# A change to a kernel

A Trainium2 kernel in raw Bass. Each change is traced through the code before it is run; then its result is given, and at the end why.

## The inputs

From the reference program:

~~~python
kernel_name = 'mk_gnn_resnorm_d2_gnn_r32_673f43'
_drawn_inputs = setup_inputs
def setup_inputs(seed: int=0):
    np.random.seed(seed)
    _w = jnp.asarray
    def _rec_inputs():
        import jax
        import jax.numpy as jnp
        _gk = jax.random.key(seed)
        x = 0.5001 + 0.2887 * jax.random.normal(jax.random.fold_in(_gk, 1), (3125, 128), jnp.float32)
        _s = jax.random.randint(jax.random.fold_in(_gk, 2), (50000,), 0, 3125, jnp.int32)
        _d = jax.random.randint(jax.random.fold_in(_gk, 3), (50000,), 0, 3125, jnp.int32)
        _loop = jnp.arange(3125, dtype=jnp.int32)
        src = jnp.concatenate([_s, _d, _loop])
        dst = jnp.concatenate([_d, _s, _loop])
        _o = jnp.argsort(dst, stable=True)
        src = src[_o]
        dst = dst[_o]
        edge_type_9 = jax.random.randint(jax.random.fold_in(_gk, 12), (103125,), 0, 9, jnp.int32)
        return (x, src, dst, edge_type_9)
    x, src, dst, edge_type_9 = _rec_inputs()
    def _L0_gnn_setup():
        import jax, jax.numpy as jnp
        import numpy as np
        N_NODES = 50000
        HIDDEN = 128
        N_REL = 9
        N_LAYERS = 3
        N_EDGES = 18750
        key = jax.random.key(seed)
        k1, k2, k3, k4, k5 = jax.random.split(key, 5)
        edge_index = jax.random.randint(k1, (2, N_EDGES), 0, N_NODES, dtype=jnp.int64 if jax.config.jax_enable_x64 else jnp.int32)
        edge_type = jax.random.randint(k2, (N_EDGES,), 0, N_REL, dtype=edge_index.dtype)
        embeddings = jax.random.uniform(k3, (N_NODES, HIDDEN), dtype=jnp.float32)
        weights = jax.random.uniform(k4, (N_LAYERS, N_REL, HIDDEN, HIDDEN), dtype=jnp.float32)
        biases = jax.random.uniform(k5, (N_LAYERS, N_REL, HIDDEN), dtype=jnp.float32)
        return {'edge_index': edge_index, 'edge_type': edge_type, 'embeddings': embeddings, 'weights': weights, 'biases': biases}
    _L0_gnn_all = _L0_gnn_setup()
    _L0_gnn_in = {k: v for k, v in _L0_gnn_all.items() if k in ('weights', 'biases')}
    del _L0_gnn_all
    def _L1_gnn_setup():
        import jax, jax.numpy as jnp
        import numpy as np
        N_NODES = 1250
        N_EDGES = 20000
        D_FEAT = 128
        key = jax.random.key(seed)
        k1, k2, k3, k4 = jax.random.split(key, 4)
        x = jax.random.normal(k1, (N_NODES, D_FEAT), dtype=jnp.float32)
        beta = jax.random.uniform(k2, (1,), dtype=jnp.float32)
        row = jax.random.randint(k3, (N_EDGES,), 0, N_NODES)
        col = (row + 1 + jax.random.randint(k4, (N_EDGES,), 0, N_NODES - 1)) % N_NODES
        edge_index = jnp.stack([row, col]).astype(jnp.int64)
        return {'x': x, 'beta': beta, 'edge_index': edge_index}
    _L1_gnn_all = _L1_gnn_setup()
    _L1_gnn_in = {k: v for k, v in _L1_gnn_all.items() if k in ('beta',)}
    del _L1_gnn_all
    return {'x': x, 'src': src, 'dst': dst, 'edge_type_9': edge_type_9, 'L0_gnn_weights': _L0_gnn_in['weights'], 'L0_gnn_biases': _L0_gnn_in['biases'], 'L1_gnn_beta': _L1_gnn_in['beta']}
def setup_inputs(seed=0):
    import zlib
    import numpy as np
    out = dict(_drawn_inputs(seed))
    spreads = {}
    factors = {}
    for name, (base, spread) in spreads.items():
        noise = np.random.default_rng([zlib.crc32(name.encode()), seed]).standard_normal(out[name].shape)
        drawn = base * np.exp(spread * noise) if base else spread * noise
        out[name] = jnp.asarray(drawn.astype(out[name].dtype))
    for name, factor in factors.items():
        out[name] = (out[name] * factor).astype(out[name].dtype)
    return out
~~~

## The kernel

This version passes the check below. Parts that the changes do not touch are left out, as marked.

~~~python
from contextlib import ExitStack
import concourse.bass as bass
from concourse import mybir
F32 = mybir.dt.float32
BF16 = mybir.dt.bfloat16
F16 = mybir.dt.float16
I32 = mybir.dt.int32
I16 = mybir.dt.int16
ALU = mybir.AluOpType
ACT = mybir.ActivationFunctionType
AX = mybir.AxisListType
P = 128
U = 8
HALF = 4
RB = 102
GR = 62
BODY = 24
PAIRS = 8
SLOTS = 4
BIG = 1.0e30
EPS = 1e-05
X0 = 6
KR = 28
KS = 14
ROW_BIT = 15
DIGIT = 11
def gnn_program(nc, x, src, dst, edge_type, weights, biases, beta, out):
    N, D = x.shape
    E = src.shape[0]
    L, R = weights.shape[0], weights.shape[1]
    NB = -(-N // P)
    NP = NB * P
    LAST = N - (NB - 1) * P
    RF = R * D
    ET = -(-E // (P * U)) * U
    FULL = E // ET
    REST = E - FULL * ET
    assert D == P and FULL == P - 1
    MB = -(-N // RB)
    NK = MB + 1
    PAD_ROW = MB * RB
    NT = -(-((E + MB * (P - 1)) // P) // BODY) * BODY
    TURNS = NT // BODY
    KW = NT + BODY
    GT = -(-E // P)
    LAP = MB - 1
    ROUNDS = GT // GR
    assert GT + LAP <= NT and ROUNDS * GR == GT and GR >= LAP + BODY and NT % PAIRS == 0 and PAIRS % SLOTS == 0
    SLOT_SHIFT = 16
    SLOT_MUL = -(-(1 << SLOT_SHIFT) // GR)
    assert GT * SLOT_MUL < 1 << 24 and all(t * SLOT_MUL >> SLOT_SHIFT == t // GR for t in range(GT))
    HN = -(-MB // SLOTS)
    TC = -(-NT // P)
    PW = P + 32
    SLO = [max(0, P * c - 32) for c in range(TC)]
    SHI = [min(GT, P * c + P) for c in range(TC)]
    assert LAP <= 32
    CP = 304
    EP = ET - CP
    HW = NT // 2
    ROW_SHIFT = 19
    ROW_MUL = -(-(1 << ROW_SHIFT) // RB)
    BLOCK_SHIFT = 10
    NINTH_SHIFT = 13
    NINTH_MUL = -(-(1 << NINTH_SHIFT) // R)
    JB = 5
    JOINT_MUL = -(-(1 << BLOCK_SHIFT) // JB)
    assert PAD_ROW * ROW_MUL < 1 << 24 and all(n * ROW_MUL >> ROW_SHIFT == n // RB for n in range(PAD_ROW + 1))
    assert all(n * NINTH_MUL >> NINTH_SHIFT == n // R for n in range(P % R * (R * NP // P) + P))
    assert all(b * JOINT_MUL >> BLOCK_SHIFT == b // JB for b in range(NB))
    assert CP <= REST and EP % KR == 0 and KR % KS == 0 and HW <= 512 and NT <= 1 << DIGIT
    assert BODY % PAIRS == 0 and BODY % U == 0 and U == 2 * SLOTS and ET <= KW and NT % SLOTS == 0
    assert R * NP < 1 << ROW_BIT and RB <= P and ROW_BIT + 7 <= 2 * DIGIT and NB % JB == 0 and PAD_ROW <= NP
    G3 = 3 * D
    XC = RF // G3
    XU = 5
    XB = 3
    XQ = NB * XC
    assert NB % XU == 0 and RF % G3 == 0
    XN = NB // XU
    BANKS = -(-NP // 512)
    assert BANKS == 7
    WIDTH = [min(512, NP - 512 * c) for c in range(BANKS)]
    CG = NB // JB
    CW = JB * RB
    assert CG <= 8 - XB and CW <= 512 and SLOTS * D <= 512
    CB = 10
    CR = 5
    CTURNS = -(-NT // CB)
    CQ = CTURNS * CB
    assert (L - 1) * TURNS < CTURNS < L * TURNS and CB % CR == 0 and CQ + CR < KW
    PARTS = [[] for _ in range(BODY)]
    for n in range(CG * CB):
        PARTS[n * BODY // (CG * CB)].append((n // CG, n % CG))
    BL = 3
    SC = BL * P
    CHUNKS = -(-NB // BL)
    SB = [min(BL, NB - BL * c) for c in range(CHUNKS)]
    SR = [min(P, MB * RB - P * (BL * c + n - 1)) for c, n in enumerate(SB)]
    SW = [P * (n - 1) + w for n, w in zip(SB, SR)]
    SK = CHUNKS * NB
    JL = 5
    SLICES = SK // JL
    VW = D + 1
    assert NB % JL == 0 and SC <= 512 and BL * VW <= 512 and SR[-1] >= LAST
    assert all(w == P for w in SR[:-1]) and SB[-1] == 1
    TO_TURN, TO_TOP, TO_SHIFT, LEAD = 2, 3, 5, NB + 7
    TO_PV, TO_OUT = LEAD + 2, LEAD + 4
    RING = 38
    assert RING >= TO_PV + 2
    table = nc.dram_tensor("scattered_edges", (P * NT, 1), I32, kind="Internal").ap()
    xt = nc.dram_tensor("x_of_type", (R * NP, D), F32, kind="Internal").ap()
    counts = nc.dram_tensor("edge_counts", (NB, P, NP), F32, kind="Internal").ap()
    absent = nc.dram_tensor("edge_absent", (NB, P, NP), BF16, kind="Internal").ap()
    with ExitStack() as ctx:
        def sb(name, shape, dt=F32):
            return ctx.enter_context(nc.sbuf_tensor(name, shape, dt))
        def sem(name):
            return ctx.enter_context(nc.semaphore(name))
# ... lines 120 to 128 left out
        iota_w = sb("iota_w", [P, RB])
        steps_down = sb("steps_down", [P, CG * P], F16)
        x0st = sb("x0st", [P, X0 - 2, 3 * D])
        arrays = sb("arrays", [P, 9, KW])
        gix, b7, tab = (arrays[:, n, :].bitcast(I32) for n in (0, 2, 3))
        rowf, wide, blk, key1, key2 = (arrays[:, n, :] for n in (1, 4, 5, 6, 7))
        blkt = arrays[:, 8, :].bitcast(I32)
        endcol = sb("endcol", [P, 1])
        ends = sb("ends", [P, MB], I32)
        betab = sb("betab", [P, 1])
        big = sb("big", [P, 1])
# ... lines 140 to 149 left out
        REGION = 26900
        region = sb("region", [P, REGION])
        used = [0]
        def part(words, dt=F32):
            a = region[:, used[0]:used[0] + words]
            used[0] += words
            assert used[0] <= REGION, used[0]
            return a if dt == F32 else a.bitcast(dt)
        eq = part(NK * ET // 2, BF16).rearrange("p (b t) -> p b t", b=NK)
        cum = part(NK * ET // 2, I16).rearrange("p (b t) -> p b t", b=NK)
        pay = part(CP * 2, I32).rearrange("p (t w) -> p t w", w=2)
        iota_s = part(NT // 2, F16)
        used[0] = MB * D
        cols = part(EP * 4)
        oh_q = part(KR * P, F16).rearrange("p (u d q) -> p u d q", u=KR, d=2)
        oh_s = part(KR * NT // 2, F16).rearrange("p (u s) -> p u s", u=KR)
        hot_q = part(KR * P // 2, F16).rearrange("p (u q) -> p u q", u=KR)
        pick = part(TC * PW).rearrange("p (c g) -> p c g", c=TC)
        wordt = part(TC * P)
        assert used[0] <= NK * ET
        keyb = blk[:, 0:ET // 2].bitcast(BF16)
        pos, posi, word = key1[:, 0:ET], blkt[:, 0:ET], key2[:, 0:ET].bitcast(I32)
        most = max(CP, EP)
        tmps = (blk[:, 0:most], wide[:, 0:most], rowf[:, 0:most], tab[:, 0:most].bitcast(F32))
        srci, dsti, typei = key1[:, 0:ET].bitcast(I32), key2[:, 0:ET].bitcast(I32), b7[:, 0:ET]
        used[0] = 0
        hn = part(MB * D)
        grow = part(GR * D)
        xst = part(XU * RF).rearrange("p (u w) -> p u w", u=XU)
        gpair = xst.rearrange("p u w -> p (u w)")[:, 0:NT].bitcast(I32)
        cl = part(CR * CG * P // 2, F16).rearrange("p (u w) -> p u w", u=CR)
        cr = part(CR * CW // 2, F16).rearrange("p (u w) -> p u w", u=CR)
        stage = part(NB * RB)
        mkst = part(NB * RB // 2, BF16)
        used[0] = 0
        unit = part(NP).rearrange("p (b d) -> p b d", b=NB)
        hA = part(NP)
        ring = part(RING * SC).rearrange("p (u w) -> p u w", u=RING)
        mk = part(3 * JL * SC // 2, BF16).rearrange("p (u j w) -> p u j w", u=3, j=JL)
        run = part(2 * SC).rearrange("p (u w) -> p u w", u=2)
        shift = part(2 * SC).rearrange("p (u w) -> p u w", u=2)
        spread = part(SC)
        ct = arrays[:, :, :].rearrange("p a w -> p (a w)")[:, 0:3 * JL * SC].rearrange("p (u j w) -> p u j w", u=3, j=JL)
        fin = wsb[:, :, :].rearrange("p r d -> p (r d)")[:, 0:NP].rearrange("p (b d) -> p b d", b=NB)
        ltri = oh[:, 0, :]
        shiftw = oh[:, 1, :]
        spots = x0st[:, :, :].rearrange("p u w -> p (u w)").bitcast(I32)
        slot_at, tile_due = spots[:, 0:NT], spots[:, NT:NT + NT // SLOTS]
        spare = oh[:, 2:8, :].rearrange("p u d -> p (u d)")
        x0 = [x0st[:, q, :] for q in range(X0 - 2)] + [spare[:, 0:G3], spare[:, G3:2 * G3]]
        iota_r = iota_w[:, 0:RB]
        ps = ctx.enter_context(nc.psum_tensor("ps", [P, 8, 512], F32))
        lane_r = ps[:, 5, 0:RB]
        lane_h = ps[:, 5, RB:RB + CG * P // 2].bitcast(F16)
        assert RB + CG * P // 2 <= 512
        s_edges = sem("s_edges")
        s_const = sem("s_const")
# ... lines 207 to 236 left out
        s_co = sem("s_co")
        s_ct = sem("s_ct")
        s_cz = sem("s_cz")
        s_cc = sem("s_cc")
        s_cm = sem("s_cm")
        s_cst = sem("s_cst")
        s_pl = sem("s_pl")
        s_un = sem("s_un")
# ... lines 245 to 263 left out
        block = ctx.enter_context(nc.Block())
        def values_of(eng, a, k, most, n, least=0):
            return nc.values_load_multi_w_load_instructions(
                a[0:1, bass.ds(k * n, n)], engines=[eng.engine], min_val=least, max_val=most)[1]
        def sums_at(k):
            return nc.values_load_multi_w_load_instructions(
                blkt[0:1, bass.ds(k * SLOTS, SLOTS)], engines=[mybir.EngineType.DVE], min_val=0, max_val=(MB - 1) * D,
                skip_runtime_bounds_check_because="blkt holds D times a group from 0 to MB - 1, made in this program")[1]
        def slots_at(k):
            return nc.values_load_multi_w_load_instructions(
                slot_at[0:1, bass.ds(k * PAIRS, PAIRS)], engines=[mybir.EngineType.PE], min_val=0, max_val=(GR - 1) * D,
                skip_runtime_bounds_check_because="slot_at holds D times a tile's number modulo GR, made in this program")[1]
        def reg_wait(eng, s, value):
            eng.wait_ge(s, value)
            eng.nop(nofuse=True)
        @block.vector
        def _(dve):
            steps = [0]
            def step(ins, mark=None):
                steps[0] += 1
                ins.then_inc(s_d, 1)
                dve.wait_ge(s_d, steps[0])
                if mark:
                    marks[mark] = steps[0]
# ... lines 288 to 343 left out
                def term(b):
                    nc_.scalar_tensor_tensor(out=tmps[b % 3][:, 0:n], in0=cum[:, b, lo:lo + n],
                                             scalar=off[:, b:b + 1], in1=eq[:, b, lo:lo + n],
                                             op0=ALU.add, op1=ALU.mult).then_inc(s_d, 1)
                    steps[0] += 1
# ... lines 349 to 390 left out
            def halves(n):
                return slice(n * HW, (n + 1) * HW)
            def plan(k):
# ... lines 394 to 423 left out
                else:
                    c = k - 13
                    w = min(P, NT - P * c)
                    nc_.tensor_scalar(pick[0:w, c, 0:SHI[c] - SLO[c]], iota_s[0:w, SLO[c]:SHI[c]], tilecol[0:w, c:c + 1],
                                      None, ALU.is_equal)
            MIDWAY = range(8, 8 + 2 * (13 + TC), 2)
            for t in range(EP):
                k = t % KR
                q, c = (cols[:, 4 * t + n:4 * t + n + 1] for n in range(2))
                if t >= KR and t % KS == 0:
                    dve.wait_ge(s_put, (t - KR) // KS + 1)
                nc_.tensor_scalar(hot_q[:, k, :], iota_s[:, 0:P], q, None, ALU.is_equal).then_inc(s_hot, 1)
                nc_.tensor_scalar(oh_s[:, k, :], iota_s, c, None, ALU.is_equal).then_inc(s_cell, 1)
                if t % 8 == 4 and t // 8 in MIDWAY:
                    plan(MIDWAY.index(t // 8))
            step(nc_.memset(hn[0:RB, :], 0.0))
# ... lines 440 to 449 left out
            def load_lanes(l):
                dve.wait_ge(s_ln, 1 + l)
            def one_hot(t):
                ins = nc_.tensor_scalar(oh[:, t % U, 0:RB], iota_r, rowf[:, t % NT:t % NT + 1], None, ALU.is_equal)
                if t % SLOTS == SLOTS - 1:
                    ins.then_inc(s_oh, 1)
            def cell_hots(q):
                nc_.tensor_scalar(cl[:, q % CR, :], lane_h, key1[:, q:q + 1], None, ALU.is_equal)
                nc_.tensor_scalar(cr[:, q % CR, :], lane_h[:, 0:CW], key2[:, q:q + 1], None, ALU.is_equal).then_inc(s_co, 1)
            dve.wait_ge(s_srt, 16)
            g, v, w = gpair[:, 0:NT], blk[:, 0:NT].bitcast(I32), tab[:, 0:NT]
# ... lines 461 to 471 left out
            step(nc_.tensor_scalar(g, g, (1 << ROW_BIT) - 1, None, ALU.bitwise_and))
            step(nc_.tensor_scalar(g, g, float(R * NP - 1), None, ALU.min))
            nc_.tensor_copy(rowf[:, NT:KW], rowf[:, 0:BODY])
            step(nc_.tensor_scalar(v, g, 7, None, ALU.arith_shift_right))
            step(nc_.tensor_scalar(w, g, P - 1, None, ALU.bitwise_and))
# ... lines 477 to 485 left out
            step(nc_.scalar_tensor_tensor(out=key2[:, 0:NT], in0=v, scalar=float(RB), in1=rowf[:, 0:NT],
                                          op0=ALU.mult, op1=ALU.add))
            step(nc_.tensor_scalar(wide[:, 0:NT], rowf[:, 0:NT], 0.0, 10000.0, ALU.min, ALU.mult))
            step(nc_.tensor_tensor(key2[:, 0:NT], key2[:, 0:NT], wide[:, 0:NT], ALU.add))
            step(nc_.tensor_scalar(wide[:, 0:NT], rowf[:, 0:NT], RB - 0.5, 10000.0, ALU.is_gt, ALU.mult))
            step(nc_.tensor_tensor(key2[:, 0:NT], key2[:, 0:NT], wide[:, 0:NT], ALU.add))
            nc_.memset(key2[:, NT:KW], -10000.0)
            nc_.memset(key1[:, NT:KW], 0.0)
            step(nc_.tensor_scalar(v, node, P - 1, None, ALU.bitwise_and))
            step(nc_.scalar_tensor_tensor(out=key1[:, 0:NT], in0=w, scalar=float(P), in1=v,
                                          op0=ALU.mult, op1=ALU.add))
            load_lanes(0)
            for q in range(CR - 1):
                cell_hots(q)
            def take_tiles(l, i, cells):
                first = NT * l
                for u in range(BODY):
                    n, t = divmod(u, SLOTS)
                    if t == 0:
                        bs = sums_at(i * (BODY // SLOTS) + n)
                        dve.wait_ge(s_used, (first + i * BODY + u) // SLOTS + 1)
                    one_hot(first + i * BODY + u + U)
                    for q, c in PARTS[u]:
                        if cells and c == 1:
                            dve.wait_ge(s_ct, i * CB + (CB * TURNS * l + q + 1))
                            cell_hots(i * CB + (CB * TURNS * l + q + CR - 1))
                    dve.wait_ge(s_add, i * BODY + (first + u + 2 * SLOTS))
                    h = hn[0:RB, bass.ds(bs[t], D)]
                    nc_.tensor_tensor(h, h, ps[0:RB, 6 + n % 2, t * D:(t + 1) * D], ALU.add).then_inc(s_add, 1)
            def take_turned(l, n, relu):
                lo, hi = SLOTS * n * RB, min(SLOTS * n + SLOTS, MB) * RB
                dve.wait_ge(s_tn, HN * (l - 1) + n + 1)
                if relu:
                    nc_.tensor_scalar(hB[:, lo:hi], ps[:, 5 + n % XB, 0:hi - lo], 0.0, None, ALU.max).then_inc(s_feat, 1)
                else:
                    nc_.tensor_copy(hB[:, lo:hi], ps[:, 5 + n % XB, 0:hi - lo]).then_inc(s_feat, 1)
            for l in range(L):
                if l:
                    for n in range(HN):
                        take_turned(l, n, True)
                    for q in range(XQ):
                        b, c, u = q // XC, q % XC, q // XC % XU
                        if c == 0 and XN * (l - 1) + b // XU:
                            dve.wait_ge(s_xd[u], 16 * (XN * (l - 1) + b // XU))
                        dve.wait_ge(s_xm, XQ * (l - 1) + q + 1)
                        nc_.tensor_tensor(xst[:, u, c * G3:(c + 1) * G3], ps[:, 5 + q % XB, 0:G3],
                                          bias[:, l * RF + c * G3:l * RF + (c + 1) * G3], ALU.add).then_inc(s_xe, 1)
                        if c == 1:
                            ins = nc_.memset(hn[0:RB, b * MB * D // NB:(b + 1) * MB * D // NB], 0.0)
                    step(ins)
                    load_lanes(l)
                full = min(TURNS, CTURNS - TURNS * l)
                for i in range(0, full):
                    take_tiles(l, i, True)
                if full < TURNS:
                    for i in range(full, TURNS):
                        take_tiles(l, i, False)
            for n in range(HN):
                take_turned(L, n, False)
            def moments(z, b):
                return nc_.bn_stats(stats[:, b, :], z[:, b, 0:D])
            def gather_moments():
                for b in range(NB):
                    ins = nc_.bn_aggr(mv[:, b, :], stats[:, b, :])
                step(ins)
            T0 = 3
            for b in range(0, NB, 4):
                n = min(4, NB - b)
                dve.wait_ge(s_t, T0 + b // 4 + 1)
                ins = nc_.tensor_tensor(nodes[:, b:b + n, 0:D], nodes[:, b:b + n, 0:D],
# ... lines 556 to 577 left out
            def keep_max(a):
                c, j = divmod(a, NB)
                w = SW[c]
                dve.wait_ge(s_ev, a + 1)
                best = run[:, c % 2, 0:w]
                if j == 0:
                    nc_.tensor_copy(best, ring[:, a % RING, 0:w]).then_inc(s_mx, 1)
                else:
                    dve.wait_ge(s_mx, a)
                    nc_.tensor_tensor(best, best, ring[:, a % RING, 0:w], ALU.max).then_inc(s_mx, 1)
            def find_top(c):
                n, w = SB[c], SR[c]
                wide_ = P if n > 1 else w
                dve.wait_ge(s_tr, c + 1)
                step(nc_.tensor_reduce(top[0:w, BL * c:BL * c + n],
                                       ps[0:w, 6, 0:n * P].rearrange("p (b m) -> p b m", b=n),
                                       AX.X, ALU.max, negate=True))
                nc_.tensor_tensor(spread[0:w, 0:n * wide_].rearrange("p (b m) -> p b m", b=n),
                                  ident[0:w, 0:wide_].unsqueeze(1).to_broadcast([w, n, wide_]),
                                  top[0:w, BL * c:BL * c + n].unsqueeze(2).to_broadcast([w, n, wide_]),
                                  ALU.mult).then_inc(s_dg, 1)
            def shifted(b):
                c, j = divmod(b, NB)
                if j == 0:
                    dve.wait_ge(s_sh, c + 1)
                s_ = ring[:, b % RING, 0:SW[c]]
                nc_.tensor_tensor(s_, s_, shift[:, c % 2, 0:SW[c]], ALU.add).then_inc(s_bs, 1)
            def weighted(b):
                c, j = divmod(b, NB)
                k = b // JL
                if b % JL == 0:
                    dve.wait_ge(s_cl[k % 3], 16 * (k // 3 + 1))
                dve.wait_ge(s_be, b + 1)
                e = ring[:, b % RING, 0:SW[c]]
                nc_.scalar_tensor_tensor(out=e, in0=e, scalar=1.0, in1=ct[:, k % 3, j % JL, 0:SW[c]],
                                         op0=ALU.min, op1=ALU.mult).then_inc(s_bw, 1)
            outs = [0]
            def sums_of(c):
                return ps[0:SR[c], 4 + c % 2, 0:SB[c] * VW].rearrange("p (t w) -> p t w", w=VW)
# ... lines 617 to 645 left out
            FULL_C = CHUNKS - 1
            for i in range(SK + LEAD + 1):
                if 1 <= i <= SK:
                    keep_max(i - 1)
                c = (i - NB - TO_TOP) // NB
                if (i - NB - TO_TOP) % NB == 0 and 0 <= c < CHUNKS:
                    find_top(c)
                if 0 <= i - LEAD < SK:
# ... lines 654 to 656 left out
                c, o = divmod(i - NB - TO_OUT, NB)
                if 0 <= c < FULL_C and o < (5 if c == FULL_C - 1 else 4):
                    finish(c, o)
            def normed(b, w=P):
                return nc_.tensor_scalar(fin[0:w, b, :], fin[0:w, b, :], mv[0:w, b, 0:1], mv[0:w, b, 1:2],
                                         ALU.subtract, ALU.mult)
            NF = BL * FULL_C
# ... lines 664 to 687 left out
        def _(sp):
# ... lines 689 to 709 left out
                sp.dma_start(xv[b * P:(b + 1) * P, 3 * c:3 * c + 3, :],
                             x0[q % X0].rearrange("p (r d) -> p r d", r=3)).then_inc(s_x0d[q % X0], 16)
            sp.wait_ge(s_d, marks["columns"])
            sp.wait_ge(s_scat, 16 * CP)
            sp.dma_start(tab[:, 0:NT], cells).then_inc(s_srt, 16)
            def pass_on(l):
                for t in range(GT):
                    sp.wait_ge(s_g[t % GR], 16 * (ROUNDS * l + t // GR + 1))
                    sp.sem_inc(s_seq, 1)
            pass_on(0)
            for l in range(1, L):
                for b in range(NB):
                    sp.wait_ge(s_xe, XB + XQ * (l - 1) + XC * (b + 1))
                    sp.dma_start(xv[b * P:(b + 1) * P, :, :],
                                 xst[:, b % XU, :].rearrange("p (r d) -> p r d", r=R)).then_inc(s_xd[b % XU], 16)
                pass_on(l)
            for u in range(XU):
                sp.wait_ge(s_xd[u], 16 * XN * (L - 1))
            sp.wait_ge(s_cst, 32 * CG * MB)
            def load_absent(k):
                if k >= 3:
                    sp.wait_ge(s_pa, JL * (k - 2))
                c, n = divmod(k, NB // JL)
                sp.dma_start(mk[:, k % 3, :, 0:SW[c]],
                             absent[JL * n:JL * n + JL, :, SC * c:SC * c + SW[c]].rearrange("j p m -> p j m"),
                             ).then_inc(s_mk[k % 3], 16)
            def load_counts(k):
                if k >= 3:
                    sp.wait_ge(s_bw, JL * (k - 2))
                c, n = divmod(k, NB // JL)
                sp.dma_start(ct[:, k % 3, :, 0:SW[c]],
                             counts[JL * n:JL * n + JL, :, SC * c:SC * c + SW[c]].rearrange("j p m -> p j m"),
                             ).then_inc(s_cl[k % 3], 16)
            for k in range(3):
                load_absent(k)
            sp.wait_ge(s_d, marks["added"])
            for k in range(3):
                load_counts(k)
            for k in range(3, 9):
                load_absent(k)
            for k in range(3, SLICES):
                if k + 6 < SLICES:
                    load_absent(k + 6)
                load_counts(k)
            for i in range(XN):
                sp.wait_ge(s_res, i + 1)
                lo, hi = i * XU, min((i + 1) * XU, NB - 1)
                sp.dma_start(out[lo * P:hi * P, :].rearrange("(b p) d -> p b d", p=P),
                             fin[:, lo:hi, :]).then_inc(s_out, 16)
# ... lines 759 to 761 left out
        def _(pool):
# ... lines 763 to 769 left out
            nc_.iota(iota_s, pattern=[[1, NT]], base=0, channel_multiplier=0,
                     allow_small_or_imprecise_dtypes=True).then_inc(s_pool, 1)
            nc_.iota(steps_down[:, :].rearrange("p (b m) -> p b m", m=P), pattern=[[P, CG], [0, P]], base=0, channel_multiplier=1,
                     allow_small_or_imprecise_dtypes=True).then_inc(s_pool, 1)
            nc_.iota(number[:, :], pattern=[[P, TC]], base=0, channel_multiplier=1,
# ... lines 775 to 792 left out
            for l in range(L):
# ... lines 794 to 799 left out
                for t in range(GT):
                    last = t + SLOTS - 1 - GR + LAP
                    if t % SLOTS == 0 and t + SLOTS - 1 >= GR:
                        pool.wait_ge(s_used, NT // SLOTS * l + last // SLOTS + 1)
                    pool.indirect_dma_start(
# ... lines 805 to 808 left out
        def _(pe):
            pe.wait_ge(s_pool, 13)
            pe.wait_ge(s_const, 112)
            def count_edges():
                pe.wait_ge(s_d, marks["counts"])
                pe.matmul(ps[:, 0, 0:NK], ltri, sm[:, 1, :], start=True, stop=True).then_inc(s_t, 1)
                pe.matmul(ps[:, 1, 0:NK], ones[:, :], sm[:, 1, :], start=True, stop=True).then_inc(s_t, 1)
            def turn_nodes(c):
                if c >= 2:
                    pe.wait_ge(s_x0c, c - 1)
                for b in range(4 * c, min(4 * c + 4, NB)):
                    mm = pe.transpose(ps[:, 2 + c % 2, (b % 4) * P:(b % 4 + 1) * P], nodes[:, b, 0:D], ident[:, :])
                mm.then_inc(s_x0t, 1)
            def first_x(b):
                pe.wait_ge(s_x0c, b // 4 + 1)
                for c in range(XC):
                    q = b * XC + c
                    if q >= 4:
                        pe.wait_ge(s_x0e, q - 3)
                    pe.matmul(ps[:, 4 + q % 4, 0:G3], ones[:, :], bias[:, c * G3:(c + 1) * G3],
                              start=True, stop=False)
                    pe.matmul(ps[:, 4 + q % 4, 0:G3], hB[:, b * P:(b + 1) * P],
                              wsb[:, 3 * c:3 * c + 3, :].rearrange("p r d -> p (r d)"),
                              start=False, stop=True).then_inc(s_x0m, 1)
            turn_nodes(0)
            for b in range(NB):
                if b % 4 == 0 and b // 4 + 1 < BANKS:
                    turn_nodes(b // 4 + 1)
                if b == 12:
# ... lines 838 to 842 left out
            for n in range(2):
                pe.matmul(ps[:, 5 + n, 0:HW], ones[0:MB - 1, :], past_t[0:MB - 1, n * HW:(n + 1) * HW],
                          start=True, stop=True)
            for n in range(2):
                pe.matmul(ps[:, 4 + 3 * n, 0:HW], shiftw[0:MB - 1, :], past_t[0:MB - 1, n * HW:(n + 1) * HW],
                          start=True, stop=True)
            for c in range(TC):
                w = min(P, NT - P * c)
                mm = pe.matmul(ps[0:w, 4, HW + c:HW + c + 1], past_t[0:MB - 1, P * c:P * c + w], shiftcol[0:MB - 1, 0:1],
                               start=True, stop=True)
            mm.then_inc(s_t, 1)
            def turn(source, ready=None):
                for b in range(NB):
                    if ready and b % 4 == 0:
                        ready(b // 4)
                    mm = pe.transpose(ps[:, b // 4, (b % 4) * P:(b % 4 + 1) * P], source(b), ident[:, :])
                    if b % 4 == 3 or b == NB - 1:
                        mm.then_inc(s_t, 1)
            pe.wait_ge(s_d, marks["totals"])
            for c in range(4):
                pe.matmul(ps[:, c, :], zerob[:, 0:P], zerob[:, :], start=True, stop=False,
                          skip_group_check=True)
            for t in range(EP):
# ... lines 866 to 868 left out
                for d in range(2):
                    for n in range(2):
                        mm = pe.matmul(ps[:, 2 * d + n, 0:HW], oh_q[:, k, d, :],
                                       oh_s[:, k, n * HW:(n + 1) * HW], start=False, stop=False,
                                       skip_group_check=True)
                if t % KS == KS - 1:
                    mm.then_inc(s_put, 1)
            for n in range(2):
                pe.matmul(ps[:, 4 + n, :], zerob[:, 0:P], zerob[:, :], start=True, stop=False, skip_group_check=True)
            pe.wait_ge(s_d, marks["words"])
            for c in range(TC):
                w = min(P, NT - P * c)
                mm = pe.transpose(ps[0:w, 6 + c // 4, c % 4 * P:(c % 4 + 1) * P], wide[:, P * c:P * c + w], ident[:, :])
                if c % 4 == 3 or c == TC - 1:
                    mm.then_inc(s_wt, 1)
            for c in range(TC):
                w = min(P, NT - P * c)
                if c % 4 == 0:
                    pe.wait_ge(s_wc, c // 4 + 1)
                for lo, hi in ((SLO[c], min(SHI[c], 512)), (max(SLO[c], 512), SHI[c])):
                    if lo < hi:
                        mm = pe.matmul(ps[:, 4 + lo // 512, lo % 512:lo % 512 + hi - lo], wordt[0:w, P * c:P * c + P],
                                       pick[0:w, c, lo - SLO[c]:hi - SLO[c]], start=False, stop=False,
                                       skip_group_check=True)
            mm.then_inc(s_pt, 1)
            pe.wait_ge(s_d, marks["rows"])
            for c in range(CG):
                pe.matmul(ps[:, c, 0:CW], zerob[:, 0:P], zerob[:, 0:CW], start=True, stop=False,
                          skip_group_check=True)
            pe.matmul(ps[:, 0, 0:RB], diag[:, P:2 * P], diag[:, P:P + RB], start=False, stop=False,
                      skip_group_check=True)
            def use_tiles(l, i, cells):
                first = NT * l
                for u in range(BODY):
                    n, t = divmod(u, SLOTS)
                    if u % PAIRS == 0:
                        at = slots_at((i * BODY + u) // PAIRS)
                        due = values_of(pe, tile_due, (i * BODY + u) // PAIRS, GT, PAIRS // SLOTS, 1)
                    if t == 0:
                        reg_wait(pe, s_seq, due[u % PAIRS // SLOTS] + GT * l)
                        pe.wait_ge(s_oh, i * (BODY // SLOTS) + (first // SLOTS + n + 1))
                        pe.wait_ge(s_add, i * BODY + (first + u + SLOTS))
                    mm = pe.matmul(ps[0:RB, 6 + n % 2, t * D:(t + 1) * D], oh[:, u % U, 0:RB], grow[:, bass.ds(at[u % PAIRS], D)],
                                   start=True, stop=True)
                    if t == SLOTS - 1:
                        mm.then_inc(s_used, 1)
                    for q, c in PARTS[u] if cells else ():
                        k = i * CB + (CB * TURNS * l + q)
                        if c == 0:
                            if q % CR == 0:
                                ready = values_of(pe, b7, k // CR, CG * (MB - 1) + 1, CR)
                            pe.wait_ge(s_co, k + 1)
                            reg_wait(pe, s_cz, ready[q % CR] + (CG - 1))
                        mm = pe.matmul(ps[:, c, 0:CW], cl[:, q % CR, c * P:(c + 1) * P], cr[:, q % CR, :],
                                       start=False, stop=False, skip_group_check=True)
                        if c == CG - 1:
                            mm.then_inc(s_ct, 1)
            def turn_steps():
                for b in range(CG):
                    mm = pe.transpose(ps[:, 5, RB + b * P // 2:RB + (b + 1) * P // 2].bitcast(BF16),
                                      steps_down[:, b * P:(b + 1) * P].bitcast(BF16), diag[:, P:2 * P])
                mm.then_inc(s_ln, 1)
            turn_steps()
            def turn_sums(l):
                pe.wait_ge(s_add, NT * l + 2 * SLOTS)
                for n in range(HN):
                    if n >= XB:
                        pe.wait_ge(s_feat, HN * (l - 1) + n - XB + 1)
                    for t in range(min(SLOTS, MB - SLOTS * n)):
                        b = SLOTS * n + t
                        mm = pe.transpose(ps[:, 5 + n % XB, t * RB:(t + 1) * RB], hn[0:RB, b * D:(b + 1) * D],
                                          ident[0:RB, 0:RB])
                    mm.then_inc(s_tn, 1)
                pe.wait_ge(s_feat, HN * l)
            for l in range(L):
                if l:
                    turn_sums(l)
                for q in range(XQ if l else 0):
                    b, c = q // XC, q % XC
                    pe.wait_ge(s_xe, XQ * (l - 1) + q + 1)
                    pe.matmul(ps[:, 5 + q % XB, 0:G3], hB[:, b * P:(b + 1) * P],
                              wsb[:, l * R + 3 * c:l * R + 3 * c + 3, :].rearrange("p r d -> p (r d)"),
                              start=True, stop=True).then_inc(s_xm, 1)
                if l:
                    pe.wait_ge(s_xe, XB + XQ * l)
                    turn_steps()
                full = min(TURNS, CTURNS - TURNS * l)
                for i in range(0, full):
                    use_tiles(l, i, True)
                if full < TURNS:
                    for i in range(full, TURNS):
                        use_tiles(l, i, False)
            pe.wait_ge(s_cz, CG + CG * MB)
            turn_sums(L)
            turn(lambda b: hB[:, b * P:(b + 1) * P])
            pe.wait_ge(s_d, marks["added"])
            turn(lambda b: unit[:, b, :], lambda c: pe.wait_ge(s_un, min(XN, (4 * c + 3) // XU + 1)))
            def scores(a):
                c, j = divmod(a, NB)
                k, w = a // JL, SW[c]
                if c == 0:
                    pe.wait_ge(s_bt, (P * j + P - 1) // 512 + 1)
                elif a == NB:
                    pe.wait_ge(s_bt, BANKS)
                if 1 <= a < 4:
                    pe.wait_ge(s_ut, a + 1)
                if a >= 4:
                    pe.wait_ge(s_ev, a - 3)
                pe.matmul(ps[:, a % 4, 0:w], hA[:, j * P:(j + 1) * P], hB[:, SC * c:SC * c + w], start=True, stop=False)
                if a % JL == 0:
                    pe.wait_ge(s_mk[k % 3], 16 * (k // 3 + 1))
                pe.matmul(ps[:, a % 4, 0:w], negi[:, :], mk[:, k % 3, j % JL, 0:w],
                          start=False, stop=True).then_inc(s_pa, 1)
            def turn_max(c):
                w = SR[c]
                pe.wait_ge(s_mx, NB * (c + 1))
                for t in range(SB[c]):
                    mm = pe.transpose(ps[0:w, 6, t * P:(t + 1) * P], run[:, c % 2, t * P:t * P + w], ident[:, :])
                mm.then_inc(s_tr, 1)
            def spread_max(c):
                pe.wait_ge(s_dg, c + 1)
                pe.matmul(ps[:, 7, 0:SW[c]], ones[0:SR[c], :], spread[0:SR[c], 0:SW[c]],
                          start=True, stop=True).then_inc(s_rp, 1)
            def weigh(b):
# ... lines 993 to 1000 left out
                for t in range(SB[c]):
                    mm = pe.matmul(ps[0:w, 4 + c % 2, t * VW:(t + 1) * VW], ring[:, b % RING, t * P:t * P + w],
                                   nodes[:, j, :], start=False, stop=(j == NB - 1), skip_group_check=True)
                mm.then_inc(s_bv, 1)
            for i in range(SK + TO_PV):
                if i < SK:
                    scores(i)
                c, o = divmod(i - NB, NB)
                if 0 <= c < CHUNKS and o == TO_TURN:
                    turn_max(c)
                if 0 <= c < CHUNKS and o == TO_SHIFT:
                    spread_max(c)
                if i >= TO_PV:
                    weigh(i - TO_PV)
        @block.scalar
        def _(act):
            def copy_turned(c):
                act.wait_ge(s_x0t, c + 1)
                n = min(4, NB - 4 * c)
                act.copy(hB[:, 4 * c * P:(4 * c + n) * P], ps[:, 2 + c % 2, 0:n * P]).then_inc(s_x0c, 1)
            copy_turned(0)
            for q in range(NB * XC):
                if q % (4 * XC) == 0 and q // (4 * XC) + 1 < BANKS:
                    copy_turned(q // (4 * XC) + 1)
                act.wait_ge(s_x0m, q + 1)
# ... lines 1026 to 1028 left out
            for t in range(EP):
                k = t % KR
                act.wait_ge(s_hot, t + 1)
                if t >= KR and t % KS == 0:
                    act.wait_ge(s_put, (t - KR) // KS + 1)
                for d in range(2):
# ... lines 1035 to 1037 left out
            for n in range(2):
                act.wait_ge(s_wt, n + 1)
                m = min(512, NT // P * P - 512 * n)
                ins = act.copy(wordt[:, 512 * n:512 * n + m], ps[:, 6 + n, 0:m])
                if 512 * n + m < NT and n:
                    ins = act.copy(wordt[0:NT % P, NT - NT % P:TC * P], ps[0:NT % P, 6 + n, m:m + P])
                ins.then_inc(s_wc, 1)
            act.wait_ge(s_d, marks["ends"])
            def refill(c, b):
                at = {b * RB // P: P + b * RB % P, b * RB // P + 1: b * RB % P}
                own = [j for j in range(c * JB, (c + 1) * JB) if j in at and (at[j] >= P or at[j] > P - RB)]
                runs = [(c * JB, (c + 1) * JB)]
                if own:
                    runs = [(lo, hi) for lo, hi in ((c * JB, own[0]), (own[-1] + 1, (c + 1) * JB)) if lo < hi]
                for lo, hi in runs:
                    ins = act.copy(ps[:, c, (lo - c * JB) * RB:(hi - c * JB) * RB], zerob[:, 0:(hi - lo) * RB])
                for j in own:
                    ins = act.copy(ps[:, c, (j - c * JB) * RB:(j - c * JB + 1) * RB], diag[:, at[j]:at[j] + RB])
                ins.then_inc(s_cz, 1)
            for b in range(MB):
                end = values_of(act, ends, b, CQ + 1, 1, 1)[0]
                reg_wait(act, s_ct, end)
                if b:
                    act.wait_ge(s_cst, 32 * CG * b)
                for c in range(CG):
                    act.copy(stage[:, CW * c:CW * (c + 1)], ps[:, c, 0:CW]).then_inc(s_cc, 1)
                    act.wait_ge(s_cc, CG * b + c + 1)
                    if b + 1 < MB:
                        refill(c, b + 1)
                    else:
                        act.sem_inc(s_cz, 1)
                act.activation(mkst, stage, ACT.Relu, bias=big[:, 0:1], scale=-BIG).then_inc(s_cm, 1)
                rows = slice(b * RB, (b + 1) * RB)
                act.wait_ge(s_cm, b + 1)
                for n, (a, t) in enumerate(((counts, stage), (absent, mkst))):
                    for c in range(CG):
                        if n or c:
                            act.wait_ge(s_cst, 16 * (2 * CG * b + CG * n + c))
                        act.dma_start(a[c * JB:(c + 1) * JB, :, rows].rearrange("j p m -> p j m"),
                                      t[:, CW * c:CW * (c + 1)].rearrange("p (j m) -> p j m", m=RB)).then_inc(s_cst, 16)
            act.wait_ge(s_d, marks["var0"])
            act.activation(sm[:, 9:11, 0:NB], sm[:, 9:11, 0:NB], ACT.Sqrt).then_inc(s_a, 1)
            act.wait_ge(s_d, marks["lengths"])
            for i in range(XN):
                act.wait_ge(s_pl, i + 1)
                for b in range(i * XU, (i + 1) * XU):
                    ins = act.activation(unit[:, b, :], nodes[:, b, 0:D], ACT.Copy, scale=sm[:, 10, b:b + 1])
                ins.then_inc(s_un, 1)
            for c in range(BANKS):
                act.wait_ge(s_t, 3 + 7 + c + 1)
                act.copy(hB[:, 512 * c:512 * c + WIDTH[c]], ps[:, c, 0:WIDTH[c]]).then_inc(s_ut, 1)
            for i in range(SK + LEAD):
                if i < SK:
                    c = i // NB
                    act.wait_ge(s_pa, i + 1)
                    if i >= RING:
                        act.wait_ge(s_bv, i - RING + 1)
                    act.copy(ring[:, i % RING, 0:SW[c]], ps[:, i % 4, 0:SW[c]]).then_inc(s_ev, 1)
                c, o = divmod(i - NB, NB)
                if 0 <= c < CHUNKS and o == TO_SHIFT:
                    act.wait_ge(s_rp, c + 1)
                    act.copy(shift[:, c % 2, 0:SW[c]], ps[:, 7, 0:SW[c]]).then_inc(s_sh, 1)
                if i >= LEAD:
                    b = i - LEAD
                    e = ring[:, b % RING, 0:SW[b // NB]]
                    act.wait_ge(s_bs, b + 1)
                    act.activation(e, e, ACT.Exp).then_inc(s_be, 1)
            NF = BL * (CHUNKS - 1)
# ... lines 1106 to 1109 left out
_INS = ['x', 'src', 'dst', 'edge_type_9', 'L0_gnn_weights', 'L0_gnn_biases', 'L1_gnn_beta']
def kernel(**inputs):
# ... lines 1112 to 1117 left out
    for name in _INS:
        a = _np.ascontiguousarray(inputs[name])
        arrays[f"in_{name}_dram"] = a
        args.append(nc.dram_tensor(f"in_{name}_dram", a.shape, _mybir.dt.from_np(a.dtype), kind="ExternalInput").ap())
    n, d = inputs['x'].shape
    args.append(nc.dram_tensor("out_0_dram", (n, d), _mybir.dt.float32, kind="ExternalOutput").ap())
# ... lines 1124 to 1127 left out
~~~

## The check

Each version is built for the chip and then run in the instruction-level simulator with its race detector on. The run must end, and the outputs must be finite and agree with the reference within bounds. A version can fail by a data race, a semaphore race, a deadlock, NaN or inf, wrong values, a read of memory that it has not written, or a refusal by the build. The simulator fills memory that was never written with NaN and refuses most reads of bytes that still belong to an earlier tile.

## Change 1, to the kernel above

~~~diff
--- before.py
+++ after.py
@@ -84,11 +84,12 @@
     CG = NB // JB
     CW = JB * RB
     assert CG <= 8 - XB and CW <= 512 and SLOTS * D <= 512
-    CB = 10
+    CB = 8
     CR = 5
+    CL = 8
     CTURNS = -(-NT // CB)
     CQ = CTURNS * CB
-    assert (L - 1) * TURNS < CTURNS < L * TURNS and CB % CR == 0 and CQ + CR < KW
+    assert (L - 1) * TURNS < CTURNS <= L * TURNS and CB % CL == 0 and CQ + CR < KW
     PARTS = [[] for _ in range(BODY)]
     for n in range(CG * CB):
         PARTS[n * BODY // (CG * CB)].append((n // CG, n % CG))
@@ -725,11 +726,12 @@
                 pass_on(l)
             for u in range(XU):
                 sp.wait_ge(s_xd[u], 16 * XN * (L - 1))
-            sp.wait_ge(s_cst, 32 * CG * MB)
             def load_absent(k):
                 if k >= 3:
                     sp.wait_ge(s_pa, JL * (k - 2))
                 c, n = divmod(k, NB // JL)
+                if n == 0:
+                    sp.wait_ge(s_cst, 32 * CG * min(MB, -(-(SC * c + SW[c]) // RB)))
                 sp.dma_start(mk[:, k % 3, :, 0:SW[c]],
                              absent[JL * n:JL * n + JL, :, SC * c:SC * c + SW[c]].rearrange("j p m -> p j m"),
                              ).then_inc(s_mk[k % 3], 16)
@@ -915,11 +917,11 @@
                     for q, c in PARTS[u] if cells else ():
                         k = i * CB + (CB * TURNS * l + q)
                         if c == 0:
-                            if q % CR == 0:
-                                ready = values_of(pe, b7, k // CR, CG * (MB - 1) + 1, CR)
+                            if q % CL == 0:
+                                ready = values_of(pe, b7, k // CL, CG * (MB - 1) + 1, CL)
                             pe.wait_ge(s_co, k + 1)
-                            reg_wait(pe, s_cz, ready[q % CR] + (CG - 1))
-                        mm = pe.matmul(ps[:, c, 0:CW], cl[:, q % CR, c * P:(c + 1) * P], cr[:, q % CR, :],
+                            reg_wait(pe, s_cz, ready[q % CL] + (CG - 1))
+                        mm = pe.matmul(ps[:, c, 0:CW], cl[:, k % CR, c * P:(c + 1) * P], cr[:, k % CR, :],
                                        start=False, stop=False, skip_group_check=True)
                         if c == CG - 1:
                             mm.then_inc(s_ct, 1)
@@ -958,8 +960,8 @@
                 if full < TURNS:
                     for i in range(full, TURNS):
                         use_tiles(l, i, False)
+            turn_sums(L)
             pe.wait_ge(s_cz, CG + CG * MB)
-            turn_sums(L)
             turn(lambda b: hB[:, b * P:(b + 1) * P])
             pe.wait_ge(s_d, marks["added"])
             turn(lambda b: unit[:, b, :], lambda c: pe.wait_ge(s_un, min(XN, (4 * c + 3) // XU + 1)))
~~~

### Trace

1. The diff, hunk by hunk.
 - Constants: `CB` goes from 10 to 8, `CL = 8` is new, and the assert is relaxed. `CTURNS`, `CQ` and `PARTS` follow.
 - SP: the single `sp.wait_ge(s_cst, 32 * CG * MB)` is removed. `load_absent` gains a per-chunk wait at `n == 0`. It touches s_cst, `mk` and the DRAM tensor `absent`.
 - PE `use_tiles`: `ready` is loaded 8 at a time from `b7`, and `cl`/`cr` are indexed by `k % CR`.
 - PE tail: `turn_sums(L)` moves ahead of `pe.wait_ge(s_cz, CG + CG * MB)`. It touches banks 5 to 7, then 0 onwards.

2. Constants. N=3125, E=103125, NB=25, NP=3200, MB=31, NT=840, TURNS=35, KW=864, GT=806, LAP=30, CG=5, CW=510, HN=8. With CB=8, CTURNS=105 and CQ=840. The asserts read 70 < 105 <= 105, 8 % 8 == 0 and 845 < 864, and all hold. CQ was also 840 with CB=10, so tables sized by it do not move. For l=2, `full` is min(35, 105-70) = 35, so cells now run through the last turn of the last layer. Before, 84-70 = 14 turns of that layer carried cells.

3. PARTS has 40 entries over 24 steps. Entry (q,1) falls at u = floor(0.6(5q+1)) = 3q, and (q,4) at floor(0.6(5q+4)) = 3q+2. DVE at u=3q waits `s_ct` for cell q, which PE reaches at u=3q+2. Can that cycle? PE at a group start u' <= 3q+2 needs the one-hots up to u'+3 <= u+5, and DVE has issued `one_hot(... + u + U)` with U=8. PE also needs `s_add` at base+u'+4. The adds start from an offset of 8 (DVE itself waits for `first + u + 2 * SLOTS`), so PE needs adds only through u'-5, and DVE has issued those through u-1. No cycle.

4. Slots of `cl`/`cr`. DVE writes `cl[:, q % CR, :]` with the global number k+4. PE now reads `k % CR`, also global. First trip: k=0 reads slot 0, which the prologue `for q in range(CR - 1)` wrote. Second turn: k=8 reads slot 3, and `cell_hots(8)` wrote slot 3. Last: k=839 reads slot 4. The overwrite by cell k+4 hits slot (k-1)%5 after `s_ct >= k+1`, so its last reader is done. The local `q % CR` would have been wrong with 8, and the new index fits.

5. `ready`. `q % CL == 0` only at q=0, where k = 8i+280l is a multiple of 8, so `b7[0:1, 8*(k//8) ...]` starts at k. The last load covers 832 to 839, within NT. `ready[q % CL]` is entry k. Eight values per load is also what `slots_at` does with PAIRS=8. The values' producer is partly left out, and its contents are not altered by the diff.

6. PE tail. `turn_sums(L)` writes banks 5, 6 and 7 after `s_add >= NT * 3 + 8`, so all DVE adds are done. The last `cell_hots` (at u=21) precede the last add on DVE, whose queue is strict FIFO by the Trainium skill's PSUM page. Banks 0 to 4, which ACT still evacuates, are touched only by `turn(...)`, which follows the s_cz wait. This hunk closes.

7. Does the new s_cst threshold cover the DRAM columns? SC=384, so chunk 0 reads columns 0 to 383 and needs ceil(384/102) = 4 blocks, 640. A middle one, c=4: ceil(1920/102) = 19. The last: (3072+90)/102 = 31. Each block issues 10 DMAs of 16, or 160 = 32*CG, and `act.wait_ge(s_cst, 16 * (...))` serialises them, so a count names its blocks exactly. The reads of `absent` are ordered. `load_counts` of a chunk follows that chunk's `load_absent` on SP, so `counts` is covered too.

8. The removed wait also held back the writes of `mk`. Where does `mk` live? Second layout: unit 3200, hA to 6400, ring 38*384 = 14592 to 20992, mk 3*5*384/2 = 2880 to 23872. Layout of the layer phase: hn 3968, grow to 11904, xst 5760 to 17664, cl 1600 to 19264, cr 1275 to 20539, stage 2550 to 23089, mkst 1275 to 24364. So `mk` at 20992..23872 lies over `stage` (20539..23089) and `mkst` (23089..24364). Slot 0 is 20992..21952 and slot 1 is 21952..22912, both inside stage; slot 2 (22912..23872) spans both.

9. Does something else order SP's first `load_absent` after ACT's final use of stage? For k=0,1,2 the only waits are `s_cst >= 640` (after block 3) at k=0 and the earlier lines of SP: `pass_on(2)`, which follows s_g for the gathers, and `sp.wait_ge(s_xd[u], 16 * XN * (L - 1))`. The s_xd counts concern xst only.

10. What does `pass_on(2)` imply? The last gather wait is at t=804: last = 804+3-62+30 = 775, so s_used >= 420+194. PE has then passed tile 775 of layer 2, turn 32, u=7. Cells reached by then are about 560+256+2, near 818 of 840. Through `reg_wait(pe, s_cz, ...)` this orders at most the evacuation of blocks whose successor PE has already begun. s_cz is incremented by `refill`, before the block's `act.activation(mkst, stage, ...)` and its ten DMAs out of stage and mkst, so even an evacuated block's later steps are not covered.

11. Block 30. ACT runs `reg_wait(act, s_ct, end)`, then `act.wait_ge(s_cst, 32 * CG * 30)`, then five copies into `stage`, the Relu into `mkst`, and the DMAs. SP's threshold for chunk 0 is 640, against 4800 at that point. No SP wait leads from ACT's block 30 to the DMA into `mk[:, 0]`, `mk[:, 1]` or `mk[:, 2]`. The Trainium skill's architecture page says engines run in parallel and synchronise only through semaphores, so nothing orders these accesses. Step 2 worsens the timing: the cells now end with the layer, while SP is free once the gathers are in.

12. Could the chain stop earlier by deadlock? SP proceeds to `sp.wait_ge(s_d, marks["added"])`, which does not hold ACT or PE, and ACT's chain needs only s_ct, s_cst, s_cc and s_cm. No hang appears.

13. Weighing: indices, slots, thresholds for DRAM and the PE reordering all hold. SP's DMA writes into `mk` overlap the bytes of `stage` and `mkst` that ACT writes and its DMAs read for block 30, with no ordering. That is unordered on every schedule. Overwritten counts could also give wrong values, but the unordered accesses come first. Forecast: a data race on SBUF.

Verdict before the run: it fails with a data race (chance of passing: 4 in 100).

### Result

The version failed with a data race.

~~~text
RaceCondition: Single-core race (core 0)
WRITE(region) without proper synchronization with prior op READ(region) which is Activation instruction #1781, but this WRITE is only synchronized with Activation instructions through #1780. The current op is SDMA packets on HWDGE queue of SP (qSPDynamicHW) engines 0,1,2,3,4,5,6,7,8,9,10,11,12,13,14,15 (#143 on engine 0).
Prior Instruction I-101460 : ACT Activation out=[dt.bfloat16@region_set+46178:[[53800, 128], [1, 2550]]] in=[dt.float32@region_set+20539:[[26900, 128], [1, 2550]], dt.float32@big_set:[[1, 128], [1, 1]], -1000000000000000000000000000000, 0] func=ActivationFunctionType.Relu  update:S[s_cm]++1
Current Instruction I-35286 :  SP DMACopy wait:S[s_cst]>=640 out=[dt.bfloat16@region_set+41984:[[53800, 128], [384, 5], [1, 384]]] in=[dt.bfloat16@edge_absent_set:[[3200, 128], [409600, 5], [1, 384]]] queue=qSPDynamicHW mode=Copy oob_is_err=True cce_op=AluOpType.bypass single_packet=False ant_dge_precooked=True  update:S[s_mk0]+=16
~~~

## Trying a fix

Steps 8 to 11 found this fault. The refused write at `region_set+41984`, word 20992, is `mk[:, 0]` behind `S[s_cst]>=640`; the prior read from word 20539 is the Relu on `stage`, Activation instruction #1781. Removing SP's full `s_cst` wait exposed it. Both slots of `run` lean on that wait too.

~~~diff
--- before.py
+++ after.py
@@ -184,8 +184,10 @@
         mkst = part(NB * RB // 2, BF16)
         used[0] = 0
+        ring = part(RING * SC).rearrange("p (u w) -> p u w", u=RING)
+        assert (MB + GR) * D <= used[0]
+        mk = part(3 * JL * SC // 2, BF16).rearrange("p (u j w) -> p u j w", u=3, j=JL)
+        assert used[0] <= (MB + GR) * D + XU * RF
         unit = part(NP).rearrange("p (b d) -> p b d", b=NB)
         hA = part(NP)
-        ring = part(RING * SC).rearrange("p (u w) -> p u w", u=RING)
-        mk = part(3 * JL * SC // 2, BF16).rearrange("p (u j w) -> p u j w", u=3, j=JL)
         run = part(2 * SC).rearrange("p (u w) -> p u w", u=2)
         shift = part(2 * SC).rearrange("p (u w) -> p u w", u=2)
@@ -1078,4 +1080,5 @@
                         act.dma_start(a[c * JB:(c + 1) * JB, :, rows].rearrange("j p m -> p j m"),
                                       t[:, CW * c:CW * (c + 1)].rearrange("p (j m) -> p j m", m=RB)).then_inc(s_cst, 16)
+            act.wait_ge(s_cst, 32 * CG * MB)
             act.wait_ge(s_d, marks["var0"])
             act.activation(sm[:, 9:11, 0:NB], sm[:, 9:11, 0:NB], ACT.Sqrt).then_inc(s_a, 1)
~~~

`mk` moves to words 14592 to 17472, inside `xst` (11904 to 17664), whose last DMAs SP has awaited through `s_xd`. ACT now waits for 4960 on `s_cst` before it writes `unit` or `ring`, which orders `run` through `s_ev`. The total stays 25792. The main risk is `hA`, now over `stage`: its writer is left out, likely DVE behind the transposes of `unit`. Scratch use in other left-out lines is a smaller risk. Chance of passing: 83 in 100.

The patched version passed the check.

The run confirms the cure; no chip ran the patched version. SP can still load the first three slices of `mk` early. From `load_absent(3)` on, `s_pa` follows ACT's full wait, so the later chunk waits add no order. ACT's wait stands before the Sqrt, sooner than its first write to `unit` needs. The try guessed at the left-out writer of `hA`: the pass reports no race there, but shows no such line.

## Why change 1 failed

The deciding rule is that a wait frees an overlaid buffer only if what it waits for is that buffer's last use or is ordered after it. It comes from the code's overlays and waits. Before the change, SP's full count, 4960, covered the last DMAs out of `stage` and `mkst`. The new 640 counts only blocks 0 to 3, enough for the DRAM rows it guards.

A chip is exposed too: the Trainium skill's architecture page calls unsynced concurrent access a real hazard, and the load could corrupt `counts` or `absent`.

The trace in hindsight. The forecast was right. Step 8 decided it by laying the two overlays side by side, and steps 9 to 11 then found no SP wait that covers ACT's use.

Step 3 is likely false at "waits `s_ct` for cell q, which PE reaches at u=3q+2". PE adds one per cell, 840 = CQ in all, yet ACT's bounds on `ends` run from 1 to `CQ + 1`. They point to one increment in unprinted lines before the first cell, so that in the first turn the value q+1 is met when cell q-1 ends. The no-cycle finding stands.

Step 11 takes block 30 as its case; the message names no block. Step 5 left the values in `b7` to unseen lines. No step asked whether `run` leaned on the removed wait as well; the patched version moves `ring` off `stage` and orders `run` through ACT.

To carry over. When a full completion wait is replaced by a per-chunk one, check what else it protected: lay out the SBUF overlay of the load's destination, and of the buffers written after it, as well as the DRAM rows it reads.
